# A change to a kernel

A Trainium2 kernel in Tile for eight cores. Each change is traced through the code before it is run; then its result is given, and at the end why.

## The inputs

From the reference program:

~~~python
kernel_name = 'mk_cond_resid_d2_seqx_r4_6558fc'
~~~

The reference program's inputs, by name, type and shape, before any split over the cores:

~~~text
x: bfloat16 [2, 1024, 256]
cond_256: bfloat16 [2, 64]
L0_cond_q_right: bfloat16 [4, 64]
L0_cond_spectral_gate: bfloat16 [1, 1, 1, 64]
L1_cond_Wq: bfloat16 [256, 256]
L1_cond_Wk: bfloat16 [256, 256]
L1_cond_Wv: bfloat16 [256, 256]
L1_cond_Wo: bfloat16 [256, 256]
L1_cond_g1w: bfloat16 [256, 64]
L1_cond_g1b: bfloat16 [256]
L1_cond_b1w: bfloat16 [256, 64]
L1_cond_b1b: bfloat16 [256]
L1_cond_g2w: bfloat16 [256, 64]
L1_cond_g2b: bfloat16 [256]
L1_cond_b2w: bfloat16 [256, 64]
L1_cond_b2b: bfloat16 [256]
L1_cond_gate_w: bfloat16 [1024, 256]
L1_cond_hid_w: bfloat16 [1024, 256]
L1_cond_out_w: bfloat16 [256, 1024]
~~~

## The kernel

This version passes the check below. Lines that stand in the diff are not repeated here, as marked.

~~~python
import ml_dtypes
import numpy as np
from contextlib import ExitStack
import concourse.bass as bass
from concourse import mybir
from concourse.libnrt import PhysicalAddress
from concourse.replica_groups import get_dma_mask_from_physical, logical_to_physical_core_id
BF = mybir.dt.bfloat16
F32 = mybir.dt.float32
I32 = mybir.dt.int32
ACT = mybir.ActivationFunctionType
OP = mybir.AluOpType
AX = mybir.AxisListType
ET = mybir.EngineType
D_LO, D_HI = 1e-20, 1e30
def input_shard_spec():
    own = ("core_b", "hbm")
    return {
        "x": ("core_a", own, None),
        "L1_cond_gate_w": (own, None),
        "L1_cond_hid_w": (own, None),
        "L1_cond_out_w": (None, own),
    }
C_ID, C_DG, C_EYE, C_MSK, C_SEL = 0, 128, 192, 200, 208
N_SEL = 32
C_END = C_SEL + 2 * N_SEL
def _const_table():
    ls = np.array([[0, -1, -1, -1], [1, 0, -1, 1], [1, 1, 0, -1], [1, -1, 1, 0]], np.float32)
    rx = np.zeros((4, 4, 4), np.float32)
    rx[0] = np.eye(4)
    rx[1] = [[0, -1, 0, 0], [1, 0, 0, 0], [0, 0, 0, 1], [0, 0, -1, 0]]
    rx[2] = [[0, 0, -1, 0], [0, 0, 0, -1], [1, 0, 0, 0], [0, 1, 0, 0]]
    rx[3] = [[0, 0, 0, -1], [0, 0, 1, 0], [0, -1, 0, 0], [1, 0, 0, 0]]
    rx[1:] *= -1.0
    tab = np.zeros((128, C_END), np.float32)
    tab[:, C_ID:C_ID + 128] = np.eye(128)
    eye = np.eye(4)
    for p in range(128):
        jj = p // 64
        tab[p, C_DG + p % 64] = 1.0
        for i in range(4):
            for jt in range(2):
                tab[p, C_EYE + i * 2 + jt] = eye[i, 2 * jt + jj]
        tab[p, C_MSK + p // 16] = 0.25
    for jj in range(2):
        s = tab[:, C_SEL + jj * N_SEL:]
        s[0, 0:16] = eye.reshape(16)
        s[1, 0:16] = ls.reshape(16)
        for i in range(4):
            for jt in range(2):
                s[2 + i, 16 + jt * 4:20 + jt * 4] = rx[i].T[2 * jt + jj]
        s[0, 24] = s[1, 25] = 1.0
        for i in range(4):
            s[2 + i, 28 + i] = 1.0
    return tab
def kernel(tc, ins, outs):
    nc = tc.nc
    x = ins["x"].rearrange("b t d -> (b t) d")
    out = outs[0].rearrange("b t d -> (b t) d")
    W = lambda n: ins["L1_cond_" + n]
    table = nc.inline_tensor(_const_table().astype(ml_dtypes.bfloat16), name="const_table")
    pe, a, v, g, sp = nc.tensor, nc.scalar, nc.vector, nc.gpsimd, nc.sync
# ... lines 63 to 78 stand in the diff
        v.memset(landB[:, :, 256:257], 1.0)
        KR = ct([128, 3, 512], BF, "KR")
        VR = ct([128, 3, 544], BF, "VR")
        FR = ct([128, 3, 1536], BF, "FR")
        cc = es.enter_context(tc.collective(replica_groups=[list(range(8))],
                                            shared_outs=[landA[:], landB[:], landR[:], KR[:], VR[:], FR[:]], sems=5))
        kvsem, fsem, semA, semB, semR = cc.sems
        main = tc.manual_schedule(engines={ET.PE, ET.Activation, ET.DVE, ET.Pool, ET.SP})
        main.__enter__()
        qn = ct([6, 64], BF, "qn")
        gt = ct([1, 64], BF, "gt")
        tab = ct([128, C_END], BF, "tab")
        xs = ct([128, 2, 256], BF, "xs")
        gw = ct([128, 4, 2, 64], BF, "gw")
        gb = ct([128, 4, 2], BF, "gb")
        tb = ct([128, 64], BF, "tb")
        wn = {n: ct([128, 2, 256], BF, n) for n in ["Wq", "Wk", "Wv", "Wo", "gate_w", "hid_w", "out_w"]}
        qp = lambda n: W(n).rearrange("(q p) d -> p q d", p=128)
        qb = lambda n: W(n).rearrange("(q p) -> p q", p=128)
        sp.dma_start(out=tab[:], in_=table[:, :])
# ... lines 99 to 129 stand in the diff
        epsn = ct([128, 1], F32, "epsn")
# ... lines 131 to 155 stand in the diff
        q8 = qs[:, 24:32].rearrange("p (a b) -> p a b", a=2)
        v.tensor_mul(sq[:], q8, q8)
        nn = ct([128, 2], F32, "nn")
        lnn = ct([128, 2], F32, "lnn")
        lns = ct([128, 1], F32, "lns")
        rs = ct([128, 1], F32, "rs")
        prod = ct([128, 4, 2, 4], F32, "prod")
        Lb = qs[:, 0:16].rearrange("p (i o k) -> p i o k", i=4, o=1).broadcast_to([128, 4, 2, 4])
        Rb = qs[:, 16:24].rearrange("p (o j k) -> p o j k", o=1, j=2).broadcast_to([128, 4, 2, 4])
        M8 = ct([128, 8], F32, "M8")
        v.tensor_reduce(nn[:], sq[:], AX.X, OP.add)
        a.activation(lnn[:], nn[:], ACT.Ln, bias=epsq[:], accum_out=lns[:])
        a.activation(rs[:], lns[:], ACT.Exp, scale=-0.5)
        v.tensor_tensor(prod[:], Lb, Rb, OP.mult)
        v.tensor_reduce(M8[:].rearrange("p (i j) -> p i j", i=4), prod[:], AX.X, OP.add)
        v.tensor_scalar(M8[:], M8[:], tg[:, 0:1], None, OP.mult)
        M = ct([128, 4, 2], BF, "M")
        v.scalar_tensor_tensor(M[:].rearrange("p i j -> p (i j)"), M8[:], rs[:], tab[:, C_EYE:C_EYE + 8],
                               OP.mult, OP.add)
        A = ct([128, 2, 256], BF, "A")
        A2 = ct([128, 2, 256], BF, "A2")
        dg = tab[:, C_DG:C_DG + 64].rearrange("p (o c) -> p o c", o=1).broadcast_to([128, 4, 64])
# ... lines 178 to 184 stand in the diff
                            tb[:].rearrange("p (o d) -> p o d", o=1).broadcast_to([128, 4, 64]), OP.mult)
            gprods.append(gp)
        def gain_sums(s):
            gs = ct([128, 4], F32, f"gs{s}")
            v.tensor_reduce(gs[:], gprods[s][:], AX.X, OP.add)
            v.tensor_tensor(gs[:], gs[:], gb[:, 2 * s:2 * s + 2].rearrange("p a q -> p (a q)"), OP.add)
            gains.append(gs)
        gain_products(0)
        def transpose4(src, t16):
            for i in range(2):
                for q in range(2):
                    pe.transpose(t16[:, i * 256 + q * 128:i * 256 + q * 128 + 128],
                                 src[:, q, i * 128:(i + 1) * 128], ident)
        flat = lambda t: t.rearrange("p a b -> p (a b)")
# ... lines 199 to 267 stand in the diff
            if slot == 0:
                return KT[:, c, kt * 128:(kt + 1) * 128]
            return KR[:, slot - 1, c * 256 + kt * 128:c * 256 + kt * 128 + 128]
        def vals(slot, kt, h):
            if slot == 0:
                return VAv[:, kt, h, :]
            return VR[:, slot - 1, kt * 272 + h * 17:kt * 272 + h * 17 + 17]
# ... lines 275 to 316 stand in the diff
                yield arm, r, lambda d: logical_to_physical_core_id(
                    (arm.logical - r + d) % 128, arm.node_id_4, trn_type="TRN2")
        def send_to_batch(pairs, sem):
            for arm, r, phys in arms([ET.Pool]):
                for s in range(1, 4):
                    dst = phys(r // 4 * 4 + (r + s) % 4)
                    pa = PhysicalAddress.from_phys(dst, node_id=arm.node_id_4)
                    mask = get_dma_mask_from_physical(arm.pa.phys, dst)
                    for src, land_ in pairs:
                        cc.remote_dma(land_[:, 3 - s], src, remote_sem=sem, pid=pa.pnc, routing_id=pa.rid,
                                      dma_engine_mask=mask)
# ... lines 328 to 339 stand in the diff
                Ov = self.Ov = O[self.lt][:, 0:272].rearrange("p (h d) -> p h d", h=16)
                rec = wt_([128, 16, 1], F32, "rec")
                v.reciprocal(rec[:], Ov[:, :, 16:17])
                On = self.On = wt_([128, 256], BF, "On")
                v.tensor_tensor(On[:].rearrange("p (h d) -> p h d", h=16), Ov[:, :, 0:16],
                                rec[:].broadcast_to([128, 16, 16]), OP.mult)
            def check(self):
                ok = wt_([128, 16, 1], F32, "ok")
# ... lines 348 to 414 stand in the diff
            def y1(self, hf):
# ... lines 416 to 530 stand in the diff
            cc.remote_dma(land_[:, r], src, remote_sem=sem, pid=pa.pnc, routing_id=pa.rid,
                          dma_engine_mask=get_dma_mask_from_physical(arm.pa.phys, root))
        def root_wait(land_, sem, phys):
# ... lines 534 to 601 stand in the diff
        v.tensor_copy(alloki[:], allok[:])
        fine = nc.values_load(alloki[0:1, 0:1], engines=[ET.SP], min_val=0, max_val=1)
# ... lines 604 to 607 stand in the diff
~~~

## The check

Each version is built for the chip and then run in the instruction-level simulator with its race detector on. The run must end, and the outputs must be finite and agree with the reference within bounds. A version can fail by a data race, a semaphore race, a deadlock, NaN or inf, wrong values, a read of memory that it has not written, or a refusal by the build. The simulator fills memory that was never written with NaN and refuses most reads of bytes that still belong to an earlier tile. Tile gives a tile its slot at its first write; tiles of one tag take their slots in the order in which the code first writes them, while other ready work may be reordered; a deadlock over slots is found when the kernel is built. The race detector takes semaphore waits and drains, with what follows from them, as order. Queue order serves between TensorE's matmuls and transposes, except in the row-tile case below; on another engine it does not order a compute instruction's write after an earlier compute instruction's read, whatever the distance. It also counts as data races, when nothing orders them, two engines on one PSUM bank and 32-partition quadrant, reads included; two matmuls from different row tiles of one tiling mode into one bank and quadrant; and two Pool instructions in which different Q7 cores both read or both write the same 16 partitions, the cores being counted from each operand's start partition. A wait on an engine's compute instruction covers its earlier compute instructions. Most reads of SBUF or PSUM bytes last written under another tensor's name are refused, padding included.

## Change 1, to the kernel above

~~~diff
--- before.py
+++ after.py
@@ -63,16 +63,14 @@
     with ExitStack() as es:
         cp = es.enter_context(tc.tile_pool(name="cp", bufs=1))
         wk = es.enter_context(tc.tile_pool(name="wk", bufs=2))
-        pp = es.enter_context(tc.tile_pool(name="pp", bufs=4))
-        ps = es.enter_context(tc.tile_pool(name="ps", bufs=2, space=bass.MemoryType.PSUM))
-        po = es.enter_context(tc.tile_pool(name="po", bufs=1, space=bass.MemoryType.PSUM))
-        pm = es.enter_context(tc.tile_pool(name="pm", bufs=2, space=bass.MemoryType.PSUM))
+        pp = es.enter_context(tc.tile_pool(name="pp", bufs=7))
+        ps = es.enter_context(tc.tile_pool(name="ps", bufs=1, space=bass.MemoryType.PSUM))
         ct = lambda shape, dt, name: cp.tile(shape, dt, name=name)
         wt_ = lambda shape, dt, name: wk.tile(shape, dt, tag=name, name=name)
-        def pmt(name="pmt"):
-            return pm.tile([128, 512], F32, tag="m", name=name)
-        def pst(name="S"):
-            return ps.tile([128, 1024], F32, tag="S", name=name)
+        ntile = [0]
+        def bank(b, nb=1):
+            ntile[0] += 1
+            return ps.tile([128, 512 * nb], F32, name=f"ps{ntile[0]}", offset=b * 2048)
         landA = ct([128, 8, 256], BF, "landA")
         landB = ct([128, 8, 258], BF, "landB")
         landR = ct([128, 8, 256], BF, "landR")
@@ -99,31 +97,30 @@
         a.dma_start(out=qn[0:2], in_=ins["cond_256"][:, :])
         sp.dma_start(out=qn[2:6], in_=ins["L0_cond_q_right"][:, :])
         a.dma_start(out=gt[:], in_=ins["L0_cond_spectral_gate"].rearrange("a b c d -> (a b c) d"))
+        a.preload_act_table_set("natural_log_exp_and_others")
         sp.dma_start(out=xs[:], in_=x.rearrange("(q p) d -> p q d", p=128))
         for i, n in enumerate(["g1", "b1"]):
             g.dma_start(out=gw[:, i], in_=qp(n + "w"))
-        a.dma_start(out=wn["Wq"][:], in_=qp("Wq"))
-        a.dma_start(out=wn["Wk"][:], in_=qp("Wk"))
-        a.dma_start(out=wn["Wv"][:], in_=qp("Wv"))
+        sp.dma_start(out=wn["Wq"][:], in_=qp("Wq"))
+        sp.dma_start(out=wn["Wk"][:], in_=qp("Wk"))
         bat = sp.snap(sp.partition_id() // 4)
         sp.dma_start(out=tb[:], in_=ins["cond_256"][bass.ds(bat, 1), :].partition_broadcast(128))
         for i, n in enumerate(["g1", "b1"]):
             sp.dma_start(out=gb[:, i], in_=qb(n + "b"))
-        a.preload_act_table_set("natural_log_exp_and_others")
-        for n in ["gate_w", "hid_w", "out_w", "Wo"]:
+        for n in ["Wv", "gate_w", "hid_w", "out_w", "Wo"]:
             sp.dma_start(out=wn[n][:], in_=qp(n))
         for i, n in ((2, "g2"), (3, "b2")):
             sp.dma_start(out=gw[:, i], in_=qp(n + "w"))
             sp.dma_start(out=gb[:, i], in_=qb(n + "b"))
         ident = tab[:, C_ID:C_ID + 128]
         jk = ct([128, 512], BF, "jk")
-        ones = ct([128, 1], BF, "ones")
         VA = ct([128, 544], BF, "VA")
         VAv = VA[:].rearrange("p (k h d) -> p k h d", k=2, h=16)
         v.memset(jk[:], 0.0)
-        v.memset(ones[:], 1.0)
         jones = ct([128, 128], BF, "jones")
         v.memset(jones[:], 1.0)
+        mean = ct([128, 128], BF, "mean")
+        v.memset(mean[:], 1.0 / 256)
         mhalf = ct([128, 1], F32, "mhalf")
         v.memset(mhalf[:], -0.5)
         v.memset(VAv[:, :, :, 16:17], 1.0)
@@ -131,25 +128,22 @@
         epsq = ct([128, 1], F32, "epsq")
         v.memset(epsn[:], 1e-6)
         v.memset(epsq[:], 1e-8)
-        def rsqrt(dst, src, eps):
-            g.tensor_scalar(src, src, eps, None, OP.add)
-            g.tensor_tensor(dst, src, mhalf[:], OP.pow)
-        def warm(k, tile, n=256):
+        def warm(k, tile, n=512):
             for _ in range(k):
                 pe.matmul(tile[:, 0:n], jk[:, 0:128], jk[:, 0:n], start=True, stop=True)
-        oJ = po.tile([128, 512], F32, tag="O1", name="oJ")
-        warm(5, oJ, 512)
+        oJ = bank(7)
+        warm(4, oJ)
         mf = ct([128, 8], F32, "mf")
         g.tensor_copy(mf[:], tab[:, C_MSK:C_MSK + 8])
-        tq = pmt("tq")
+        tq = bank(0)
         for jj in range(2):
             r = slice(64 * jj, 64 * jj + 64)
             pe.matmul(tq[r, 0:N_SEL], qn[:], tab[0:6, C_SEL + jj * N_SEL:C_SEL + (jj + 1) * N_SEL],
                       start=True, stop=True)
-        tg = pmt("tg")
+        tg = bank(1)
         for jj in range(2):
             r = slice(64 * jj, 64 * jj + 64)
-            pe.matmul(tg[r, 0:1], gt[:], ones[0:1, :], start=True, stop=True)
+            pe.matmul(tg[r, 0:1], gt[:], jones[0:1, 0:1], start=True, stop=True)
         qs = ct([128, N_SEL], F32, "qs")
         v.tensor_copy(qs[:], tq[:, 0:N_SEL])
         sq = ct([128, 2, 4], F32, "sq")
@@ -178,7 +172,7 @@
         for jt in range(2):
             v.tensor_tensor(A[:, jt].rearrange("p (i c) -> p i c", i=4), dg,
                             M[:, :, jt:jt + 1].broadcast_to([128, 4, 64]), OP.mult)
-        gains, gprods = [], []
+        gains, gprods, bbs = [], [], []
         def gain_products(s):
             gp = ct([128, 4, 64], F32, f"gprod{s}")
             g.tensor_tensor(gp[:], gw[:, 2 * s:2 * s + 2].rearrange("p a q d -> p (a q) d"),
@@ -199,69 +193,86 @@
         xT = ct([128, 2, 256], BF, "xT")
         wt = {n: ct([128, 2, 256], BF, n + "T") for n in ["Wq", "Wk", "Wv", "Wo"]}
         FW = ct([128, 3, 512], BF, "FW")
-        t = po.tile([128, 512], F32, tag="O0", name="txT")[:].bitcast(BF)
+        t = bank(2)[:].bitcast(BF)
         transpose4(xs, t)
         a.copy(flat(xT[:]), t[:, 0:512])
-        tw = pst("tw")
-        tq16, tk16 = tw[:, 0:512].bitcast(BF), tw[:, 512:1024].bitcast(BF)
-        transpose4(wn["Wq"], tq16)
-        transpose4(wn["Wk"], tk16)
+        tqk = bank(3)[:].bitcast(BF)
+        transpose4(wn["Wq"], tqk)
+        transpose4(wn["Wk"], tqk[:, 512:1024])
         KT = ct([128, 2, 256], BF, "KT")
         Qs = ct([128, 2, 2, 128], BF, "Qs")
         QP = ct([128, 2, 2, 8, 128], BF, "QP")
         xn = ct([128, 2, 256], BF, "xn")
-        x1q = [pmt(f"x1{q}")[:, 0:256] for q in range(2)]
         tsl = [slice(q * 128, (q + 1) * 128) for q in range(2)]
-        warm(3, oJ)
+        x1T = [bank(4 + q)[:, 0:256] for q in range(2)]
+        tv16 = bank(6)[:].bitcast(BF)
+        def mean_square(dst, sqs):
+            for i in range(2):
+                pe.matmul(dst, mean[:], sqs[:, i * 128:(i + 1) * 128], start=i == 0, stop=i == 1)
+        def ln_exp(src, eps, name):
+            ln = wt_([128, 128], F32, "ln")
+            inv = wt_([128, 128], F32, name)
+            a.activation(ln[:], src, ACT.Ln, bias=eps)
+            a.activation(inv[:], ln[:], ACT.Exp, scale=-0.5)
+            return inv
         for q in range(2):
+            for c in range(2):
+                for i in range(2):
+                    pe.matmul(x1T[q][:, c * 128:(c + 1) * 128], A[:, i, c * 128:(c + 1) * 128], xT[:, i, tsl[q]],
+                              start=i == 0, stop=i == 1)
+        sqs = [wt_([128, 256], BF, "sqs") for q in range(2)]
+        for q in range(2):
+            a.activation(sqs[q][:], x1T[q], ACT.Square)
+        v.tensor_copy(flat(wt["Wq"][:]), tqk[:, 0:512])
+        v.tensor_copy(flat(wt["Wk"][:]), tqk[:, 512:1024])
+        gain_sums(0)
+        bb = ct([128, 2], BF, "bb")
+        v.tensor_copy(bb[:], gains[0][:, 2:4])
+        bbb = ct([128, 2, 128], BF, "bbb")
+        for i in range(2):
+            g.tensor_scalar(bbb[:, i], jones[:], gains[0][:, 2 + i:3 + i], None, OP.mult)
+        ms = [bank(0)[:, 0:128], bank(1)[:, 0:128]]
+        transpose4(wn["Wv"], tv16)
+        mean_square(ms[0], sqs[0])
+        mean_square(ms[1], sqs[1])
+        inv1 = [ln_exp(ms[q], epsn[:], "inv") for q in range(2)]
+        a.copy(flat(wt["Wv"][:]), tv16[:, 0:512])
+        tbias = bank(2)
+        bq = ct([128, 4], F32, "bq")
+        for j, (nm, c) in enumerate([("Wq", 0), ("Wk", 0), ("Wq", 1), ("Wk", 1)]):
             for i in range(2):
-                pe.matmul(x1q[q], xT[:, i, tsl[q]], A[:, i, :], start=i == 0, stop=i == 1)
-        tv = pst("tv")
-        tv16 = tv[:, 0:512].bitcast(BF)
-        transpose4(wn["Wv"], tv16)
-        warm(6, oJ)
-        ss1 = [wt_([128, 1], F32, "ss") for q in range(2)]
-        inv1 = [wt_([128, 1], F32, "inv") for q in range(2)]
-        for q in range(2):
-            junk = wt_([128, 256], BF, "junk")
-            ln = wt_([128, 1], F32, "ln")
-            a.activation(junk[:], x1q[q], ACT.Square, scale=1.0 / 16, accum_out=ss1[q][:])
-            a.activation(ln[:], ss1[q][:], ACT.Ln, bias=epsn[:])
-            a.activation(inv1[q][:], ln[:], ACT.Exp, scale=-0.5)
-        v.tensor_copy(flat(wt["Wq"][:]), tq16[:, 0:512])
-        v.tensor_copy(flat(wt["Wk"][:]), tk16[:, 0:512])
-        gain_sums(0)
-        z1 = []
-        def own_z(q):
-            z = wt_([128, 256], BF, "z")
-            v.tensor_scalar(z[:], x1q[q], inv1[q][:], None, OP.mult)
-            z1.append(z)
-        zt = {}
-        def own_zt(q, tiles):
+                pe.matmul(tbias[:, j:j + 1], wt[nm][:, i, c * 128:(c + 1) * 128], bb[:, i:i + 1],
+                          start=i == 0, stop=i == 1)
+        v.tensor_copy(bq[:], tbias[:, 0:4])
+        def own_xn(q):
             for i in range(2):
-                zt[q, i] = tiles[i]
-                pe.transpose(tiles[i], z1[q][:, i * 128:(i + 1) * 128], ident)
-        def own_xn(q, i, eng):
-            src, gi, bi = zt[q, i], gains[0][:, i:i + 1], gains[0][:, 2 + i:3 + i]
-            if eng is a:
-                a.activation(xn[:, i, tsl[q]], src, ACT.Identity, scale=gi, bias=bi)
-            else:
-                v.tensor_scalar(xn[:, i, tsl[q]], src, gi, bi, OP.mult, OP.add)
-        def own_proj(q, nm, c, dst):
+                v.scalar_tensor_tensor(xn[:, i, tsl[q]], x1T[q][:, i * 128:(i + 1) * 128], gains[0][:, i:i + 1],
+                                       inv1[q][:], OP.mult, OP.mult)
+        pr = {}
+        def own_proj(q, nm, c, t):
+            dst = pr[q, nm, c] = t
             for i in range(2):
                 pe.matmul(dst, wt[nm][:, i, c * 128:(c + 1) * 128], xn[:, i, tsl[q]], start=i == 0, stop=i == 1)
+        def own_proj_out(q, nm, c, eng):
+            dst = Qs[:, q, c] if nm == "Wq" else KT[:, c, tsl[q]]
+            j = 2 * c + (nm == "Wk")
+            if eng is a:
+                a.activation(dst, pr[q, nm, c], ACT.Identity, bias=bq[:, j:j + 1])
+            else:
+                v.tensor_scalar(dst, pr[q, nm, c], bq[:, j:j + 1], None, OP.add)
         def q_masks(lt, c, hs, eng):
             for h in hs:
-                m = tab[:, C_MSK + h:C_MSK + h + 1]
                 if eng is a:
                     a.activation(QP[:, lt, c, h], Qs[:, lt, c], ACT.Copy, scale=mf[:, h:h + 1])
                 else:
-                    eng.tensor_scalar(QP[:, lt, c, h], Qs[:, lt, c], m, None, OP.mult)
+                    eng.tensor_scalar(QP[:, lt, c, h], Qs[:, lt, c], tab[:, C_MSK + h:C_MSK + h + 1], None, OP.mult)
         vt = {}
-        def own_v(q):
-            t = vt[q] = pmt()
+        def own_v(q, t):
+            vt[q] = t
             for i in range(2):
-                pe.matmul(t[:, 0:256], xn[:, i, tsl[q]], wt["Wv"][:, i], start=i == 0, stop=i == 1)
+                pe.matmul(t[:, 0:256], bbb[:, i], wt["Wv"][:, i], start=i == 0, stop=False)
+            for i in range(2):
+                pe.matmul(t[:, 0:256], xn[:, i, tsl[q]], wt["Wv"][:, i], start=False, stop=i == 1)
         def own_v_out(q):
             v.tensor_copy(VAv[:, q, :, 0:16], vt[q][:, 0:256].rearrange("p (h d) -> p h d", h=16))
         def keys(slot, c, kt):
@@ -275,42 +286,48 @@
         def fw(n, s):
             j = ("gate_w", "hid_w", "out_w").index(n)
             return (FW[:, j] if s == 0 else FR[:, s - 1, j * 512:(j + 1) * 512]).rearrange("p (i m) -> p i m", i=2)
-        tiles = [(0, kt, lt, c) for lt in range(2) for kt in range(2) for c in range(2)]
-        tiles += [(s, kt, lt, c) for lt in range(2) for s in range(1, 4) for kt in range(2) for c in range(2)]
+        own = [[(0, kt, 0, 0, hf) for kt in range(2) for hf in range(2)] +
+               [(0, kt, 0, 1, hf) for hf in range(2) for kt in range(2)],
+               [(0, kt, 1, c, hf) for c in range(2) for kt in range(2) for hf in range(2)]]
+        rem = [[(s, kt, lt, c, hf) for s in range(1, 4) for kt in range(2) for c in range(2) for hf in range(2)]
+               for lt in range(2)]
+        EARLY = 6
+        units = own[0] + own[1][:EARLY] + rem[0] + own[1][EARLY:] + rem[1]
+        sizes = [1, 1, 2, 2, 2] + [3] * 18 + [2]
+        tiles, k = [], 0
+        for w in sizes:
+            tiles.append(units[k:k + w])
+            k += w
         n = len(tiles)
-        last = {lt: max(i for i, t in enumerate(tiles) if t[2] == lt) for lt in range(2)}
-        first = {lt: min(i for i, t in enumerate(tiles) if t[2] == lt) for lt in range(2)}
-        St, Pt, O = {}, {}, {}
-        def scores(i, hfs=(0, 1)):
-            s, kt, lt, c = tiles[i]
-            if i not in St:
-                St[i] = pst()
-            S = St[i]
-            for hf in hfs:
-                pe.matmul(S[:, hf * 512:(hf + 1) * 512], keys(s, c, kt),
+        St, Pt, O, ndone = {}, {}, {}, {0: 0, 1: 0}
+        tile_of = {u: (i, j) for i, us in enumerate(tiles) for j, u in enumerate(us)}
+        def scores(i):
+            S = St[i] = bank(3 * (i % 2), len(tiles[i]))
+            for j, (s, kt, lt, c, hf) in enumerate(tiles[i]):
+                pe.matmul(S[:, j * 512:(j + 1) * 512], keys(s, c, kt),
                           QP[:, lt, c, hf * 4:hf * 4 + 4].rearrange("p h l -> p (h l)"), start=True, stop=True)
         def probs(i):
-            P = Pt[i] = pp.tile([128, 1024], BF, tag="P", name="P")
-            S = St.pop(i)
-            for w in ((0, 512), (512, 1024)) if i == 0 else ((0, 1024),):
-                a.activation(P[:, w[0]:w[1]], S[:, w[0]:w[1]], ACT.Exp)
-        def weighted(i):
-            s, kt, lt, c = tiles[i]
-            P = Pt.pop(i)
-            if lt not in O:
-                O[lt] = po.tile([128, 512], F32, tag=f"O{lt}", name=f"O{lt}")
-            for hh in range(8):
-                h = c * 8 + hh
-                pe.matmul(O[lt][:, h * 17:(h + 1) * 17], P[:, hh * 128:(hh + 1) * 128], vals(s, kt, h),
-                          start=(i == first[lt] and hh == 0), stop=(i == last[lt] and hh == 7))
-        def ffn_weight(j, nm):
-            t16 = pmt()[:].bitcast(BF)
+            w = len(tiles[i]) * 512
+            P = Pt[i] = pp.tile([128, 1536], BF, tag="P", name="P")
+            a.activation(P[:, 0:w], St.pop(i)[:, 0:w], ACT.Exp)
+        def weighted(us):
+            for u in us:
+                s, kt, lt, c, hf = u
+                i, j = tile_of[u]
+                if lt not in O:
+                    O[lt] = bank(6 + lt)
+                for hh in range(4):
+                    h = c * 8 + hf * 4 + hh
+                    pe.matmul(O[lt][:, h * 17:(h + 1) * 17], Pt[i][:, j * 512 + hh * 128:j * 512 + hh * 128 + 128],
+                              vals(s, kt, h), start=ndone[lt] == 0, stop=ndone[lt] == 127)
+                    ndone[lt] += 1
+        twt = {}
+        def weight_tr(nm, t16):
+            twt[nm] = t16
             transpose4(wn[nm], t16)
-            v.tensor_copy(FW[:, j], t16[:, 0:512])
-        def wo_weight():
-            t16 = pmt()[:].bitcast(BF)
-            transpose4(wn["Wo"], t16)
-            v.tensor_copy(flat(wt["Wo"][:]), t16[:, 0:512])
+        def weight_out(nm):
+            dst = flat(wt["Wo"][:]) if nm == "Wo" else FW[:, ("gate_w", "hid_w", "out_w").index(nm)]
+            v.tensor_copy(dst, twt[nm][:, 0:512])
         def arms(engines):
             for arm in tc.SwitchCoreId(engines, n=512):
                 r = arm.logical % 8
@@ -328,12 +345,12 @@
         OT = ct([128, 2, 256], BF, "OT")
         xn2 = ct([128, 2, 256], BF, "xn2")
         act = ct([128, 8, 256], BF, "act")
-        resA = ct([128, 256], BF, "resA")
-        resB = ct([128, 258], BF, "resB")
+        resA, resB = landA[:, 0], landB[:, 0]
         okt = ct([128, 2, 16], BF, "okt")
+        k4 = lambda t: t.rearrange("p (k l) -> p k l", k=4)
         class Tail:
-            def __init__(self, lt, late):
-                self.lt, self.late = lt, late
+            def __init__(self, lt):
+                self.lt = lt
                 self.ls = slice(lt * 128, (lt + 1) * 128)
                 self.hv, self.e = {}, {}
             def norm(self):
@@ -348,67 +365,89 @@
                 v.tensor_scalar(ok[:], self.Ov[:, :, 16:17], D_LO, None, OP.is_ge)
                 v.scalar_tensor_tensor(okt[:, self.lt].rearrange("p (h o) -> p h o", o=1),
                                        self.Ov[:, :, 16:17], D_HI, ok[:], OP.is_le, OP.mult)
-            def tr(self):
-                self.trt = pst("tr") if self.late else pmt("tr")
-                t16 = self.trt[:, 0:512].bitcast(BF)
+            def tr(self, b):
+                t16 = bank(b)[:].bitcast(BF)
                 for i in range(2):
                     pe.transpose(t16[:, i * 128:(i + 1) * 128], self.On[:, i * 128:(i + 1) * 128], ident)
                 v.tensor_copy(OT[:, :, self.ls], t16[:, 0:256].rearrange("p (i l) -> p i l", i=2))
-            def h0(self):
-                self.h = po.tile([128, 512], F32, tag="O0", name="h") if self.late else pmt("h")
+            def h0(self, b):
+                self.h = bank(b)[:, 0:256]
+                for c in range(2):
+                    for i in range(2):
+                        pe.matmul(self.h[:, c * 128:(c + 1) * 128], A[:, i, c * 128:(c + 1) * 128],
+                                  xT[:, i, self.ls], start=c == 0 and i == 0, stop=False)
+            def h1(self):
+                for c in range(2):
+                    for i in range(2):
+                        pe.matmul(self.h[:, c * 128:(c + 1) * 128], wt["Wo"][:, i, c * 128:(c + 1) * 128],
+                                  OT[:, i, self.ls], start=False, stop=c == 1 and i == 1)
+            def square_act(self):
+                self.sq = wt_([128, 256], BF, "sqs")
+                a.activation(self.sq[:], self.h, ACT.Square)
+            def square_dve(self):
+                hs = wt_([128, 256], F32, "hs")
+                v.tensor_copy(hs[:], self.h)
+                self.h = hs[:]
+                self.sq = wt_([128, 256], BF, "sqs")
+                v.tensor_tensor(self.sq[:], hs[:], hs[:], OP.mult)
+            def rms_act(self, b):
+                t = bank(b)[:, 0:128]
+                mean_square(t, self.sq)
+                self.inv = ln_exp(t, epsn[:], "inv")[:]
+            def rms_pool(self, b):
+                t = bank(b)
                 for i in range(2):
-                    pe.matmul(self.h[:, 0:256], xT[:, i, self.ls], A[:, i], start=i == 0, stop=False)
-            def h1(self):
-                for i in range(2):
-                    pe.matmul(self.h[:, 0:256], OT[:, i, self.ls], wt["Wo"][:, i], start=False, stop=i == 1)
-            def rms(self):
-                junk = wt_([128, 256], BF, "junk")
-                self.ss = wt_([128, 1], F32, "ss")
-                self.inv = wt_([128, 1], F32, "inv")
-                self.hb = wt_([128, 256], BF, "hb")
-                if self.late:
-                    a.activation(junk[:], self.h[:, 0:256], ACT.Square, scale=1.0 / 16, accum_out=self.ss[:])
-                else:
-                    self.copy_h()
-                    v.scalar_tensor_tensor(junk[:], self.hb[:], 1.0 / 256, self.hb[:], OP.mult, OP.mult,
-                                           accum_out=self.ss[:])
-                rsqrt(self.inv[:], self.ss[:], 1e-6)
-            def copy_h(self):
-                v.tensor_copy(self.hb[:], self.h[:, 0:256])
-            def diag(self):
-                self.dg = wt_([128, 128], BF, "dgi")
-                v.tensor_scalar(self.dg[:], ident, self.inv[:], None, OP.mult)
+                    pe.matmul(t[:, 0:1], self.sq[:, i * 128:(i + 1) * 128], mean[:, 0:1], start=i == 0, stop=i == 1)
+                ss = wt_([128, 1], F32, "ss")
+                self.inv1 = wt_([128, 1], F32, "inv1")
+                v.tensor_scalar(ss[:], t[:, 0:1], 1e-6, None, OP.add)
+                g.tensor_tensor(self.inv1[:], ss[:], mhalf[:], OP.pow)
+            def spread(self, b):
+                dgi = wt_([128, 128], BF, "dgi")
+                v.tensor_scalar(dgi[:], ident, self.inv1[:], None, OP.mult)
+                self.inv = bank(b)[:, 0:128]
+                pe.matmul(self.inv, jones[:], dgi[:], start=True, stop=True)
             def xn(self):
                 for i in range(2):
-                    t = pmt("txn")
-                    pe.matmul(t[:, 0:128], self.hb[:, i * 128:(i + 1) * 128], self.dg[:], start=True, stop=True)
                     gi, bi = gains[1][:, i:i + 1], gains[1][:, 2 + i:3 + i]
-                    if self.late and i == 1:
-                        a.activation(xn2[:, i, self.ls], t[:, 0:128], ACT.Identity, scale=gi, bias=bi)
-                    else:
-                        v.tensor_scalar(xn2[:, i, self.ls], t[:, 0:128], gi, bi, OP.mult, OP.add)
-            def proj(self, nm, hf, pair):
-                if not pair:
-                    t = pmt()[:]
-                else:
-                    if nm == "gate_w":
-                        self.GH = pst("GH")
-                    t = self.GH[:, 0:512] if nm == "gate_w" else self.GH[:, 512:1024]
-                self.hv[nm, hf] = t
-                for k in range(4):
+                    u = wt_([128, 128], BF, f"u{i}")
+                    v.scalar_tensor_tensor(u[:], self.h[:, i * 128:(i + 1) * 128], gi, self.inv, OP.mult, OP.mult)
+                    v.tensor_scalar(xn2[:, i, self.ls], u[:], bi, None, OP.add)
+            def proj(self, nm, hf, b, ks=range(4)):
+                if 0 in ks:
+                    self.hv[nm, hf] = bank(b)
+                t = self.hv[nm, hf]
+                for k in ks:
                     w = fw(nm, hf * 2 + k // 2)
                     for i in range(2):
                         pe.matmul(t[:, k * 128:(k + 1) * 128], w[:, i, (k % 2) * 128:(k % 2) * 128 + 128],
                                   xn2[:, i, self.ls], start=i == 0, stop=i == 1)
-            def nonlin(self, hf):
-                e = self.e[hf] = wt_([128, 512], F32, "e")
-                a.activation(e[:], self.hv["gate_w", hf], ACT.Silu)
-            def gate(self, hf):
-                k4 = lambda t: t.rearrange("p (k l) -> p k l", k=4)
-                v.tensor_tensor(act[:, hf * 4:hf * 4 + 4, self.ls], k4(self.e[hf][:]), k4(self.hv["hid_w", hf]),
+            def gate_in(self, hf):
+                self.e[hf] = ct([128, 512], F32, f"e{hf}")
+                v.tensor_scalar(self.e[hf][:], self.hv["gate_w", hf][:], -80.0, None, OP.max)
+            def gate_exp(self, hf, part=0):
+                if part != 3:
+                    r = self.hv["r", hf] = ct([128, 512], F32, f"r{hf}")
+                    a.activation(r[:], self.e[hf][:], ACT.Exp, scale=-1.0)
+                    a.activation(r[:], r[:], ACT.Ln, bias=1.0)
+                if part != 2:
+                    r = self.hv["r", hf]
+                    a.activation(r[:], r[:], ACT.Exp, scale=-1.0)
+            def gate_hid(self, hf):
+                v.tensor_tensor(self.e[hf][:], self.e[hf][:], self.hv["hid_w", hf][:], OP.mult)
+            def gate_out(self, hf):
+                v.tensor_tensor(act[:, hf * 4:hf * 4 + 4, self.ls], k4(self.e[hf][:]), k4(self.hv["r", hf][:]),
                                 OP.mult)
-            def y0(self):
-                self.y = pmt("y") if self.late else po.tile([128, 512], F32, tag="O1", name="y")
+            def silu(self, hf):
+                self.e[hf] = wt_([128, 512], F32, "e")
+                a.activation(self.e[hf][:], self.hv["gate_w", hf][:], ACT.Silu)
+            def silu_out(self, hf, parts=1):
+                w = 4 // parts
+                for k in range(0, 4, w):
+                    v.tensor_tensor(act[:, hf * 4 + k:hf * 4 + k + w, self.ls], k4(self.e[hf][:])[:, k:k + w],
+                                    k4(self.hv["hid_w", hf][:])[:, k:k + w], OP.mult)
+            def y0(self, b):
+                self.y = bank(b)
                 for i in range(2):
                     pe.matmul(self.y[:, 0:256], xT[:, i, self.ls], A2[:, i], start=i == 0, stop=False)
                     pe.matmul(self.y[:, 0:256], OT[:, i, self.ls], wt["Wo"][:, i], start=False, stop=False)
@@ -416,115 +455,132 @@
                 for k in range(hf * 4, hf * 4 + 4):
                     pe.matmul(self.y[:, 0:256], act[:, k, self.ls], fw("out_w", k // 2)[:, k % 2],
                               start=False, stop=k == 7)
-            def out(self):
-                a.copy((resA[:], resB[:, 0:256])[self.lt], self.y[:, 0:256])
-        TA, TB = Tail(0, False), Tail(1, True)
+            def out(self, eng):
+                dst = (resA, resB[:, 0:256])[self.lt]
+                if eng is a:
+                    a.copy(dst, self.y[:, 0:256])
+                else:
+                    v.tensor_copy(dst, self.y[:, 0:256])
+        TA, TB = Tail(0), Tail(1)
         slots = {i: [] for i in range(n)}
         def at(i, *fs):
             slots[i] += fs
-        at(1, lambda: q_masks(1, 0, range(8), v))
-        at(2, lambda: q_masks(1, 1, range(8), v))
-        at(4, lambda: ffn_weight(0, "gate_w"))
-        at(5, lambda: ffn_weight(1, "hid_w"))
-        at(6, lambda: ffn_weight(2, "out_w"))
-        at(7, wo_weight, lambda: gain_sums(1))
-        b = last[0]
-        at(b, TA.norm)
-        at(b + 1, TA.tr, TA.check)
-        at(b + 2, TA.h0, TA.h1)
-        at(b + 3, TA.rms)
-        at(b + 6, TA.diag)
-        at(b + 7, TA.xn)
-        at(b + 9, lambda: TA.proj("gate_w", 0, False))
-        at(b + 10, lambda: TA.proj("hid_w", 0, False))
-        at(b + 11, TB.h0)
-        own_z(0)
-        otile = lambda j, nm: po.tile([128, 512], F32, tag=f"O{j}", name=nm)[:].bitcast(BF)[:, 0:128]
-        own_zt(0, [otile(0, "zt00"), otile(1, "zt01")])
-        own_xn(0, 0, v)
-        own_xn(0, 1, a)
-        q0, k0 = pst("q0"), pst("k0")
+        iA = max(tile_of[u][0] for u in rem[0])
+        late = own[1][:EARLY]
+        lag = {0: [], 1: tiles[0], 2: tiles[1] + tiles[2]}
+        def late_weights():
+            t = bank(7)[:].bitcast(BF)
+            twt["out_w"], twt["Wo"] = t[:, 0:512], t[:, 512:1024]
+        def part(nm, i):
+            for q in range(2):
+                pe.transpose(twt[nm][:, i * 256 + q * 128:i * 256 + q * 128 + 128],
+                             wn[nm][:, q, i * 128:(i + 1) * 128], ident)
+        at(5, lambda: weight_out("gate_w"), lambda: weight_out("hid_w"), late_weights, lambda: part("out_w", 0))
+        at(6, lambda: part("out_w", 1), lambda: part("Wo", 0))
+        at(7, lambda: part("Wo", 1), lambda: weight_out("out_w"), lambda: weight_out("Wo"), lambda: gain_sums(1))
+        at(9, lambda: weighted(late[:2]))
+        at(10, lambda: weighted(late[2:4]))
+        at(11, lambda: weighted(late[4:]))
+        at(iA, TA.norm)
+        at(iA + 1, lambda: TA.tr(6), TA.check)
+        at(iA + 2, lambda: TA.h0(6), TA.h1, TA.square_dve)
+        at(iA + 3, lambda: TA.rms_pool(6))
+        at(iA + 4, lambda: TA.spread(6), TA.xn)
+        at(iA + 5, lambda: TA.proj("gate_w", 0, 6, (0, 1)))
+        at(iA + 6, lambda: TA.proj("gate_w", 0, 6, (2, 3)), lambda: TA.gate_in(0))
+        at(iA + 7, lambda: TA.proj("hid_w", 0, 6), lambda: TA.gate_hid(0))
+        at(n - 2, lambda: TB.h0(0), lambda: TA.proj("gate_w", 1, 1), lambda: TA.gate_in(1))
+        t7 = bank(7)[:].bitcast(BF)
+        weight_tr("gate_w", t7[:, 0:512])
+        own_xn(0)
+        b0, b2, b6 = bank(0), bank(2), bank(6)
+        own_proj(0, "Wk", 0, b2[:, 0:128])
+        own_proj(0, "Wq", 0, b0[:, 0:128])
+        own_proj_out(0, "Wk", 0, a)
+        own_proj_out(0, "Wq", 0, v)
+        own_proj(0, "Wq", 1, b6[:, 0:128])
+        own_proj(0, "Wk", 1, b6[:, 128:256])
+        own_v(0, bank(1))
+        weight_tr("hid_w", t7[:, 512:1024])
+        q_masks(0, 0, range(3), v)
+        q_masks(0, 0, (3, 4), a)
+        scores(0)
+        q_masks(0, 0, (5, 6, 7), v)
+        scores(1)
+        own_xn(1)
+        b2 = bank(2)
         for c in range(2):
-            own_proj(0, "Wq", c, q0[:, c * 512:c * 512 + 128])
-            own_proj(0, "Wk", c, k0[:, c * 512:c * 512 + 128])
-        v.tensor_copy(flat(wt["Wv"][:]), tv16[:, 0:512])
-        own_z(1)
-        z16 = pmt("zt1")[:].bitcast(BF)
-        own_zt(1, [z16[:, 0:128], z16[:, 128:256]])
-        a.copy(Qs[:, 0], q0[:].rearrange("p (c l) -> p c l", c=2)[:, :, 0:128])
-        v.tensor_copy(KT[:, :, tsl[0]], k0[:].rearrange("p (c l) -> p c l", c=2)[:, :, 0:128])
-        q_masks(0, 0, range(5), v)
-        q_masks(0, 0, (5, 6, 7), a)
-        q_masks(0, 1, (5, 6, 7), g)
-        scores(0)
-        own_v(0)
-        q_masks(0, 1, range(5), v)
-        scores(1)
-        own_xn(1, 0, v)
-        own_xn(1, 1, v)
-        qk1 = pmt("qk1")
-        for c in range(2):
-            own_proj(1, "Wk", c, qk1[:, 256 + c * 128:256 + c * 128 + 128])
-        for c in range(2):
-            own_proj(1, "Wq", c, qk1[:, c * 128:c * 128 + 128])
+            own_proj(1, "Wk", c, b2[:, c * 128:(c + 1) * 128])
+        own_proj_out(0, "Wq", 1, v)
+        own_proj_out(1, "Wk", 0, v)
+        q_masks(0, 1, (6, 7), g)
         own_v_out(0)
-        v.tensor_copy(KT[:, :, tsl[1]], qk1[:, 256:512].rearrange("p (c l) -> p c l", c=2))
+        own_proj_out(0, "Wk", 1, v)
+        own_proj_out(1, "Wk", 1, v)
         for i in range(n):
             probs(i)
-            if i == 0:
-                own_v(1)
-                v.tensor_copy(Qs[:, 1], qk1[:, 0:256].rearrange("p (c l) -> p c l", c=2))
-                own_v_out(1)
             if i + 2 < n:
                 scores(i + 2)
-            weighted(i)
+            if i == 0:
+                b5 = bank(5)
+                own_v(1, b5[:, 256:512])
+                own_v_out(1)
+                q_masks(0, 1, range(6), v)
+                for c in range(2):
+                    own_proj(1, "Wq", c, b5[:, c * 128:(c + 1) * 128])
+                for c in range(2):
+                    own_proj_out(1, "Wq", c, v)
+                q_masks(1, 0, range(8), v)
+                q_masks(1, 1, range(8), v)
+            weighted(lag.get(i, tiles[i] if i not in (5, 6) else []))
             for f in slots[i]:
                 f()
-            if i == 0:
+            if i == 1:
                 send_to_batch(((KT[:].rearrange("p c m -> p (c m)"), KR), (VA[:], VR)), kvsem)
                 cc.wait_inc(kvsem, 6 * 16, acquire=[KR[:], VR[:]])
+                gain_products(1)
                 g.tensor_scalar(A2[:], A[:], 2.0, None, OP.mult)
-                gain_products(1)
             if i == 8:
                 send_to_batch(((FW[:].rearrange("p j m -> p (j m)"), FR),), fsem)
                 cc.wait_inc(fsem, 3 * 16, acquire=[FR[:]])
-        a.preload_act_table_set("silu_and_others")
+        TA.gate_exp(0)
+        TA.proj("hid_w", 1, 2)
         TB.norm()
-        TA.proj("gate_w", 1, True)
-        TA.proj("hid_w", 1, True)
-        TA.nonlin(0)
-        TB.tr()
+        TB.tr(3)
+        TA.gate_exp(1, 2)
         TB.h1()
         TB.check()
-        pe.matmul(TB.trt[:, 512:544], jones[:], okt[:].rearrange("p a h -> p (a h)"), start=True, stop=True)
-        TB.rms()
-        TA.nonlin(1)
-        TA.gate(0)
-        TB.copy_h()
-        TA.y0()
+        TB.square_act()
+        TA.gate_exp(1, 3)
+        TA.gate_hid(1)
+        TA.gate_out(0)
+        TB.rms_act(4)
+        a.preload_act_table_set("silu_and_others")
+        TA.y0(1)
         TA.y1(0)
-        TB.diag()
         TB.xn()
+        TB.proj("gate_w", 0, 5)
+        TB.silu(0)
+        TB.proj("hid_w", 0, 6)
+        TA.gate_out(1)
+        TB.proj("gate_w", 1, 3)
+        TB.silu(1)
+        TA.y1(1)
+        TB.proj("hid_w", 1, 4)
+        TB.silu_out(0)
+        TA.out(v)
+        TB.y0(7)
+        TB.y1(0)
+        TB.silu_out(1, 2)
+        TB.y1(1)
+        TB.out(a)
+        tcnt = bank(2)
+        pe.matmul(tcnt[:, 0:32], jones[:], okt[:].rearrange("p a h -> p (a h)"), start=True, stop=True)
         cnt = ct([128, 1], F32, "cnt")
         cnti = ct([1, 1], I32, "cnti")
-        v.tensor_reduce(cnt[:], TB.trt[:, 512:544], AX.X, OP.add)
+        v.tensor_reduce(cnt[:], tcnt[:, 0:32], AX.X, OP.add)
         v.tensor_copy(cnti[:], cnt[0:1])
         v.tensor_scalar(resB[:, 256:258], cnt[:].broadcast_to([128, 2]), 4095.5, None, OP.is_ge)
-        TA.gate(1)
-        TB.proj("gate_w", 0, True)
-        TB.proj("hid_w", 0, True)
-        TB.nonlin(0)
-        TA.y1(1)
-        TB.proj("gate_w", 1, True)
-        TB.proj("hid_w", 1, True)
-        TB.nonlin(1)
-        TA.out()
-        TB.gate(0)
-        TB.y0()
-        TB.y1(0)
-        TB.gate(1)
-        TB.y1(1)
-        TB.out()
         def send_to_root(land_, src, sem, arm, r, phys):
             root = phys(0)
             pa = PhysicalAddress.from_phys(root, node_id=arm.node_id_4)
@@ -534,68 +590,65 @@
             nrecv = sum(get_dma_mask_from_physical(phys(s), phys(0)).bit_count() for s in range(1, 8))
             cc.wait_inc(sem, nrecv, acquire=[land_[:, 1:8]])
         halves = out.rearrange("(r q p) d -> q p r d", p=128, q=2)
-        def store(q, own, land_):
-            sp.dma_start(out=halves[q][:, 0], in_=own[:, 0:256])
-            sp.dma_start(out=halves[q][:, 1:8], in_=land_[:, 1:8, 0:256])
+        def store(q, land_):
+            sp.dma_start(out=halves[q], in_=land_[:, :, 0:256])
         for arm, r, phys in arms([ET.Pool, ET.SP]):
             if r == 0:
                 cc.wait_entry_barrier(synchronizes=[landA[:]])
                 root_wait(landA, semA, phys)
-                store(0, resA, landA)
+                store(0, landA)
             else:
-                send_to_root(landA, resA[:], semA, arm, r, phys)
+                send_to_root(landA, resA, semA, arm, r, phys)
         main.__exit__(None, None, None)
         good = nc.values_load(cnti[0:1, 0:1], min_val=0, max_val=4096)
         with tc.If(good < 4096):
             for lt in range(2):
-                O[lt] = po.tile([128, 512], F32, tag=f"O{lt}", name=f"Of{lt}")
+                O[lt] = bank(6 + lt)
                 for h in range(16):
                     c, hh = h // 8, h % 8
-                    S = pst()
+                    S = bank(3 * (h % 2), 2)
                     for s in range(4):
                         mv = KT[:, c, :] if s == 0 else KR[:, s - 1, c * 256:c * 256 + 256]
                         pe.matmul(S[:, s * 256:(s + 1) * 256], QP[:, lt, c, hh], mv, start=True, stop=True)
                     mx = wt_([128, 1], F32, "mx")
                     v.tensor_reduce(mx[:], S[:], AX.X, OP.max)
                     v.tensor_scalar(mx[:], mx[:], -1.0, None, OP.mult)
-                    P = pp.tile([128, 1024], BF, tag="P", name="P")
-                    a.activation(P[:], S[:], ACT.Exp, bias=mx[:])
-                    t16 = pmt()[:].bitcast(BF)
+                    P = pp.tile([128, 1536], BF, tag="P", name="P")
+                    a.activation(P[:, 0:1024], S[:], ACT.Exp, bias=mx[:])
+                    t16 = bank(2 + 3 * (h % 2))[:].bitcast(BF)
                     for k in range(8):
                         pe.transpose(t16[:, k * 128:(k + 1) * 128], P[:, k * 128:(k + 1) * 128], ident)
-                    PT = pp.tile([128, 1024], BF, tag="P", name="PT")
-                    v.tensor_copy(PT[:], t16)
+                    PT = pp.tile([128, 1536], BF, tag="P", name="PT")
+                    v.tensor_copy(PT[:, 0:1024], t16)
                     for k in range(8):
                         pe.matmul(O[lt][:, h * 17:(h + 1) * 17], PT[:, k * 128:(k + 1) * 128], vals(k // 2, k % 2, h),
                                   start=(h == 0 and k == 0), stop=(h == 15 and k == 7))
-                T = Tail(lt, True)
+                T = Tail(lt)
                 T.norm()
-                T.tr()
-                T.h0()
+                T.tr(3)
+                T.h0(4)
                 T.h1()
-                T.rms()
-                T.copy_h()
-                T.diag()
+                T.square_act()
+                T.rms_act(5)
                 T.xn()
                 for hf in range(2):
-                    T.proj("gate_w", hf, True)
-                    T.proj("hid_w", hf, True)
-                    T.nonlin(hf)
-                    T.gate(hf)
-                T.y0()
+                    T.proj("gate_w", hf, 0)
+                    T.proj("hid_w", hf, 1)
+                    T.silu(hf)
+                    T.silu_out(hf)
+                T.y0(2)
                 T.y1(0)
                 T.y1(1)
-                T.out()
+                T.out(a)
         for arm, r, phys in arms([ET.Pool, ET.SP]):
             if r == 0:
                 cc.wait_entry_barrier(synchronizes=[landB[:]])
                 root_wait(landB, semB, phys)
-                store(1, resB, landB)
+                store(1, landB)
                 root_wait(landR, semR, phys)
             else:
-                send_to_root(landB, resB[:], semB, arm, r, phys)
-                send_to_root(landR, resA[:], semR, arm, r, phys)
-        v.tensor_copy(landB[0:1, 0:1, 256:257].rearrange("p r d -> p (r d)"), resB[0:1, 256:257])
+                send_to_root(landB, resB, semB, arm, r, phys)
+                send_to_root(landR, resA, semR, arm, r, phys)
         allok = ct([1, 1], F32, "allok")
         alloki = ct([1, 1], I32, "alloki")
         v.tensor_reduce(allok[:], landB[0:1, :, 256], AX.X, OP.min)
@@ -604,4 +657,5 @@
         with tc.If(fine < 1):
             for arm, r, phys in arms([ET.SP]):
                 if r == 0:
-                    store(0, resA, landR)
+                    sp.dma_start(out=halves[0][:, 0], in_=resA)
+                    sp.dma_start(out=halves[0][:, 1:8], in_=landR[:, 1:8])
~~~

### Trace

1. The hunks in order.
- Pools: `pp` goes from 4 to 7 bufs. `ps`, `po` and `pm` become one `ps` pool, with `bank(b, nb)` placing a tile at PSUM byte `b * 2048`.
- Loads: Wq and Wk move to SP, and `mean` is added.
- Start: `tq` in bank 0, `tg` in bank 1, `oJ` in bank 7.
- Own projections: x1 is held transposed in banks 4 and 5. `ms` uses banks 0 and 1, `tbias` bank 2, Wq and Wk transposes bank 3, Wv transposes bank 6.
- Scores: units of 512 columns are packed in tiles at bank 0 or 3. `O` is in banks 6 and 7.
- Tail: every step takes a bank number. `resA` and `resB` become slices of `landA` and `landB`.
- Loop slots, closing sequence, stores, fallback and recovery store follow the new helpers.

2. Early banks. Is every bank's earlier tile finished before its next tile is written? `tq` is last read by the copy to `qs`, and `tg` by the `M8` multiply; both stand before `ms` is written in banks 0 and 1. `t` in bank 2 is read by `a.copy(flat(xT[:]), ...)`, ahead of `tbias`. `tv16` in bank 6 is read by the `a.copy` into `wt["Wv"]`, ahead of `b6`. `oJ` is not touched after `warm(4, oJ)`. These lifetimes do not interleave.

3. Accumulation groups. `x1T[q]` holds two groups in one bank, each started with `start=i == 0`. They run one after the other, so the second start clears written-bits of a finished group only, and bits rather than data, as the Trainium skill states on its PSUM page. The four `tbias` columns follow the same pattern. In `own_v` one group spans `bbb` (start at i=0) and `xn` (stop at i=1). All consistent.

4. Values and operands. `mean` is 1/256, so the matmul gives the mean square on every partition. Bias: W(xn + b) = W xn + W b, with `bq` added on the way out and `bbb` giving the V term. `bq` column `2 * c + (nm == "Wk")` is Wq0=0, Wk0=1, Wq1=2, Wk1=3, which matches the enumerate order. `own_xn` reads `x1T` from PSUM and `inv1` from SBUF. In `Tail.xn`, TA has `hs` in SBUF with `inv` in PSUM, TB the reverse. One PSUM tensor each, which VectorE needs.

5. Tile counts. Units: 8 + 8 + 24 + 24 = 64. Sizes: 8 + 18*3 + 2 = 64, so n = 24. Tiles 0 to 4 are own[0], tiles 5 and 6 the early six of own[1], tiles 7 to 14 rem[0], tile 15 two own[1] units and one of rem[1], 16 to 23 the rest. Hence iA = 14. Each lt gets 32 units of 4 matmuls, 128, agreeing with `stop=ndone[lt] == 127`.

6. P slots. With 7 bufs, tiles 7 to 11 can take the slots of tiles 0 to 4 while tile 5's P and tile 6's P are held. The late units are consumed at trips 9, 10 and 11, before `probs(12)`. No cycle there.

7. Score banks. Trip 0 writes tile 2 into banks 0 and 1, after `probs(0)` and after `own_v_out(0)` read bank 1. Trip 1 writes tile 3 into banks 3 and 4; `own_xn(0)` has read bank 4 by then. Trip 3 writes tile 5 into banks 3 to 5, after `b5` is drained in trip 0. At trip 22, `TB.h0(0)` and bank 1 follow `probs(22)`. Tile 23 uses banks 3 and 4, and `TB.tr(3)` follows `probs(23)`.

8. Bank 7. `t7` is read by `weight_out("gate_w")` and `weight_out("hid_w")` at trip 5, then `late_weights` takes the bank. Those are read at trip 7, and `O[1]` is first written at trip 9. `TB.check` reads `O[1]` before `TB.y0(7)`. Sound.

9. Bank 6. `b6` is read by both `own_proj_out` calls before the loop, then `O[0]` is first written at trip 1. Its last matmul is in trip 14, where `TA.norm` reads it. Trip 15 runs `at(iA + 1, lambda: TA.tr(6), TA.check)`. Is `O[0]` finished when `TA.tr(6)` takes its bank? `norm` sets `self.Ov = O[self.lt][:, 0:272]`, a view of PSUM and not a copy. `check` then reads `self.Ov[:, :, 16:17]` twice on VectorE, in the `tensor_scalar` with `D_LO` and in the `scalar_tensor_tensor` with `D_HI`. So `O[0]` is still live when `tr` makes `bank(6)`, and its last accessor is in `check`.

10. Following step 9. The first transpose into the new tile needs the bytes released by `O[0]`, and that release depends on all of `O[0]`'s accessors, `check` included. `tr` ends with `v.tensor_copy(OT[:, :, self.ls], t16...)` on VectorE, which needs the transposes. `check` stands after that copy on the same VectorE queue, whose order `tc.manual_schedule` fixes as the code writes it. So the transposes wait for `check`, `check` waits behind the copy, and the copy waits for the transposes: a closed cycle. The removed code had `self.trt = pst("tr") if self.late else pmt("tr")`, a separate slot from `O0`.

11. Could another reading of the overlap rescue it? If the builder let the transposes proceed, `check` would read bank 6 under `O[0]`'s name after another tile wrote it, which is refused too. The column-16 sums `h*17+16` reach from 16 to 271 in fp32, bytes 64 to 1087, while the transposes cover bytes 0 to 511. The bytes do overlap.

12. Remaining places. `TB` calls `tr(3)` before `check`, but its `O[1]` is in bank 7, so that order is harmless. The fallback never calls `check`. `resA` and `resB` are slot 0 of the landing buffers, while peers send to `land_[:, r]` with r from 1 to 7. Column 256 of slots 1 to 7 on other cores keeps the memset of 1.0, so `allok` has written operands.

13. Weighing. The only fault found is bank 6 at trip 15, and it holds on every schedule because VectorE's order is fixed. The likely first failure is a slot deadlock between the transposes and `TA.check`, met at build; a refused stale read is the less likely form.

Verdict before the run: it deadlocks (chance of passing: 7 in 100).

### Result

The version deadlocked.

~~~text
concourse.bass_interp.DeadlockException: Deadlock detected!
Tile ps40_5274 (needed by I-5275, InstMatmult from kernel.py::371) is waiting for a slot of tag 'offset=12288 bytes=2048 bufs=1 align_bytes=32' of pool 'ps' (bufs=1); all of that tag's slots are held by ps23_390.
If the tiles on a line above must be live at the same time, raise bufs= for their tag or give some of them another tag.
If tiles on the same bytes must be live at the same time, give one of them other bytes, for example with offset= or a larger ring window.
Core 0, ins I-5276, InstMatmult from kernel.py::371 deadlocked waiting for instruction I-5275, InstMatmult from kernel.py::371 to start in instruction I-5276
Core 0, ins I-5277, InstTensorCopy from kernel.py::372 deadlocked waiting for instruction I-5276, InstMatmult from kernel.py::371 to complete in instruction I-5277
Core 0, ins I-5277, InstTensorCopy from kernel.py::372 deadlocked waiting for instruction I-5275, InstMatmult from kernel.py::371 to complete in instruction I-5277
Core 0, ins I-5279, InstTensorScalarPtr from kernel.py::365 deadlocked waiting for instruction I-5277, InstTensorCopy from kernel.py::372 to start in instruction I-5279
Core 0, ins I-5280, InstTensorScalarPtr from kernel.py::366 deadlocked waiting for instruction I-5279, InstTensorScalarPtr from kernel.py::365 to complete in instruction I-5280
Core 0, ins I-5284, InstMatmult from kernel.py::307 deadlocked waiting for instruction I-5276, InstMatmult from kernel.py::371 to start in instruction I-5284
Core 0, ins I-5285, InstMatmult from kernel.py::307 deadlocked waiting for instruction I-5284, InstMatmult from kernel.py::307 to start in instruction I-5285
Core 0, ins I-5286, InstMatmult from kernel.py::307 deadlocked waiting for instruction I-5284, InstMatmult from kernel.py::307 to start in instruction I-5286
Core 0, ins I-5287, InstMatmult from kernel.py::321 deadlocked waiting for instruction
~~~

## Trying a fix

Steps 9 and 10 found this fault. ps40_5274 is the bank 6 tile of TA.tr(6), at offset=12288; its holder ps23_390 is O[0]. I-5279 and I-5280 are TA.check, queued behind copy I-5277. The cut message shows no other slot wait. TA.check must precede TA.tr(6).

~~~diff
--- before.py
+++ after.py
@@ -483,5 +483,5 @@
         at(11, lambda: weighted(late[4:]))
         at(iA, TA.norm)
-        at(iA + 1, lambda: TA.tr(6), TA.check)
+        at(iA + 1, TA.check, lambda: TA.tr(6))
         at(iA + 2, lambda: TA.h0(6), TA.h1, TA.square_dve)
         at(iA + 3, lambda: TA.rms_pool(6))
~~~

With the check first, both reads of O[0] need only its finished matmuls and stand ahead of the copy out of the transposes, so bank 6 is released without a wait on that copy. No tile is added and okt has the same values. TB keeps its order, since O[1] is in bank 7 and tr(3) takes bank 3. The remaining risk is a second fault in the later bank reuse, the closing sequence or the landing slots now used as sources, which the first deadlock hid. Chance of passing: 82 in 100.

The patched version gave wrong values.

~~~text
AssertionError: relative error 3.119394e-01 > 2e-2
assert 0.31193935207835916 < 0.02
~~~

### A second try, on top of the first

The run ended with finite values, so the slot deadlock is gone; a second fault that it hid now shows as relative error 0.3119 against 2e-2. The message names no line; the code does. TA.gate_in(0) puts the clamped gate into e[0]. TA.gate_hid(0), queued at iA + 7 = trip 21, multiplies e[0] by the hid_w projection in place. TA.gate_exp(0) stands after the loop and takes Exp with scale=-1.0 of that product, so gate_out(0) gives gate*hid*sigmoid(gate*hid) instead of gate*hid*sigmoid(gate). Half of TA's hidden units are wrong, on every core. Half 1 has the right order: gate_exp(1, 2) reads e[1] before gate_hid(1). The repair has to put the exponential's read first. Moving the multiply down, behind TA.gate_exp(0), leaves ScalarE's sequence as it is.

~~~diff
--- before.py
+++ after.py
@@ -489,5 +489,5 @@
         at(iA + 5, lambda: TA.proj("gate_w", 0, 6, (0, 1)))
         at(iA + 6, lambda: TA.proj("gate_w", 0, 6, (2, 3)), lambda: TA.gate_in(0))
-        at(iA + 7, lambda: TA.proj("hid_w", 0, 6), lambda: TA.gate_hid(0))
+        at(iA + 7, lambda: TA.proj("hid_w", 0, 6))
         at(n - 2, lambda: TB.h0(0), lambda: TA.proj("gate_w", 1, 1), lambda: TA.gate_in(1))
         t7 = bank(7)[:].bitcast(BF)
@@ -545,4 +545,5 @@
                 cc.wait_inc(fsem, 3 * 16, acquire=[FR[:]])
         TA.gate_exp(0)
+        TA.gate_hid(0)
         TA.proj("hid_w", 1, 2)
         TB.norm()
~~~

The Exp now reads the clamped gate, and the in-place multiply waits for that read, so act receives silu(gate) times hid. Bank 6 keeps the projection longer, but its next tile comes only with TB.proj("hid_w", 0, 6), after the multiply, and ScalarE's first Exp waits for nothing behind the multiply on VectorE, so no cycle closes. A further wrong value could still be hidden under this error; the other gate, bias and transpose orders recount correctly. Chance of passing: 88 in 100.

The patched version passed the check.

The pass bears out both causes; the patched version was not run on a chip. The patch cures both faults. It gives up the half-0 multiply inside the loop, at trip 21. In the first try, "must precede" is too strong: a bank for `TA.tr` that is free at that point would also break the cycle. In the second try, "has to put the exponential's read first" is too strong as well: a product written to a tile of its own would leave the clamped gate in `e[0]` for the later `Exp`.

## Why change 1 failed

Two rules decide. In the language, a tile's release depends on all its accessors, so a tile at the same offset cannot be written before the old tile's last reader, a reader through a kept view such as `self.Ov` included. In the old kernel `pmt("tr")` lay in pool `pm`, apart from tag `O0` in `po`, so the order `tr`, `check` was harmless.

The second rule is that an in-place write belongs after the last read of the old value. Tile keeps a read and a write of the same bytes in the order in which the code makes them. It therefore faithfully orders a read that the code places too late, and that read gets the new value, with no race and no deadlock to report. Before the change `TA.nonlin(0)` made `e` by `Silu` straight from the gate projection, and `gate` multiplied it afterwards into `act`, so nothing was overwritten.

On a chip. The build stops while the instructions are being ordered, so no program exists and nothing reaches a chip.

The trace in hindsight. The forecast of a deadlock was right, by the real cause, which steps 9 and 10 decided.

Recounted: 64 units, n = 24, iA = 14, 128 matmuls for each lt, bytes 64 to 1087 against 0 to 511. All stand.

Step 1 is false in "every step takes a bank number": `norm`, `check`, `h1`, `xn`, `gate_in`, `gate_hid` and others take none.

Step 4 followed values through the own projections and `Tail.xn` but not through the new gate chain. No step examined `e[0]`, so the second fault was missed, and step 13's "The only fault found" left it out of the weighing. The deadlock hid it until the first try ran.

The result settles step 11's doubt: the build stopped on slots, without a refused read. No deciding step rested on left-out lines.

To carry over. When separate PSUM pools are replaced by fixed bank offsets, list for each reused bank every remaining reader of the old tile, views kept in attributes included, and check that none is queued behind an instruction that needs the new tile. When a computation is split into steps placed apart, check also that no in-place step comes before a later step that still needs the old value.
